# A change to a kernel

A Trainium2 kernel in raw Bass. Each change is traced through the code before it is run; then its result is given, and at the end why.

## The inputs

From the reference program:

~~~python
kernel_name = 'mk_decoder_postln_d4_seqx_r4_c4b520'
~~~

The reference program's inputs, by name, type and shape:

~~~text
x: float32 [8, 256, 256]
ctx_1024: float32 [8, 77, 256]
L0_attn_qkv_w: float32 [256, 768]
L0_attn_qkv_b: float32 [768]
L0_attn_w1_write: float32 [256, 64]
L0_attn_w2_write: float32 [256, 64]
L0_attn_w1_read: float32 [256, 64]
L0_attn_w2_read: float32 [256, 64]
L0_attn_kv_geo_w: float32 [256, 512]
L0_attn_out_w: float32 [256, 256]
L0_attn_out_b: float32 [256]
L0_attn_kv_gate: float32 []
L0_attn_mem_scale: float32 [16]
L0_attn_decay_logits: float32 [16]
L0_xattn_ln1_w: float32 [256]
L0_xattn_ln1_b: float32 [256]
L0_xattn_ln2_w: float32 [256]
L0_xattn_ln2_b: float32 [256]
L0_xattn_Wq: float32 [256, 1024]
L0_xattn_Wkv: float32 [256, 2048]
L0_xattn_Wo: float32 [1024, 256]
L0_ffn_router_w: float32 [256, 8]
L0_ffn_w1: float32 [8, 256, 256]
L0_ffn_w2: float32 [8, 256, 256]
L0_ffn_shared_gate_up: float32 [256, 512]
L0_ffn_shared_down: float32 [256, 256]
L0_ffn_shared_gate_w: float32 [256, 1]
L1_attn_Wq: float32 [256, 256]
L1_attn_bq: float32 [256]
L1_attn_Wk: float32 [256, 256]
L1_attn_bk: float32 [256]
L1_attn_Wv: float32 [256, 256]
L1_attn_bv: float32 [256]
L1_xattn_ln1_g: float32 [256]
L1_xattn_ln1_b: float32 [256]
L1_xattn_ln2_g: float32 [256]
L1_xattn_ln2_b: float32 [256]
L1_xattn_Wq: float32 [256, 1024]
L1_xattn_Wkv: float32 [256, 2048]
L1_xattn_Wo: float32 [1024, 256]
L1_ffn_expert_sel: float32 [16, 256]
L1_ffn_keys: float32 [16, 256, 64]
L1_ffn_values: float32 [16, 64, 256]
L1_ffn_route_scale: float32 [1]
L2_attn_Wq_w: float32 [256, 256]
L2_attn_Wq_b: float32 [256]
L2_attn_Wk_w: float32 [256, 256]
L2_attn_Wk_b: float32 [256]
L2_attn_Wv_w: float32 [256, 256]
L2_attn_Wv_b: float32 [256]
L2_attn_Wo_w: float32 [256, 256]
L2_attn_Wo_b: float32 [256]
L2_xattn_Wq: float32 [256, 256]
L2_xattn_bq: float32 [256]
L2_xattn_Wk: float32 [256, 256]
L2_xattn_bk: float32 [256]
L2_xattn_Wv: float32 [256, 256]
L2_xattn_bv: float32 [256]
L2_xattn_Wp: float32 [256, 256]
L2_xattn_bp: float32 [256]
L2_ffn_rhs: float32 [256, 256]
L3_attn_W_in: float32 [1024, 256]
L3_attn_b_in: float32 [1024]
L3_attn_W_gate: float32 [512, 256]
L3_attn_b_gate: float32 [512]
L3_attn_W_out: float32 [256, 512]
L3_attn_b_out: float32 [256]
L3_attn_A_log: float32 [512, 16]
L3_attn_B_mat: float32 [512, 16]
L3_attn_C_mat: float32 [512, 16]
L3_attn_D_vec: float32 [512]
L3_xattn_Wq: float32 [256, 256]
L3_xattn_bq: float32 [256]
L3_xattn_Wk: float32 [256, 256]
L3_xattn_bk: float32 [256]
L3_xattn_Wv: float32 [256, 256]
L3_xattn_bv: float32 [256]
L3_xattn_Wo: float32 [256, 256]
L3_xattn_bo: float32 [256]
L3_ffn_gate_w: float32 [256, 8]
L3_ffn_w1: float32 [8, 256, 1024]
L3_ffn_w2: float32 [8, 1024, 256]
~~~

## The kernel

This version passes the check below. Parts that the changes do not touch are left out, as marked.

~~~python
from collections import namedtuple
from contextlib import ExitStack
import numpy as np
import concourse.bass as bass
from concourse import mybir
F32 = mybir.dt.float32
BF16 = mybir.dt.bfloat16
I32 = mybir.dt.int32
U32 = mybir.dt.uint32
ALU = mybir.AluOpType
ACT = mybir.ActivationFunctionType
AX = mybir.AxisListType
P = 128
B = 8
T = 256
D = 256
C = D // P
TT = T // P
# ... lines 19 to 26 left out
BANK = 512
W_COLS = 9984
DH16 = D // H
HB = 64
# ... lines 31 to 51 left out
CONST = columns([("ident", 128), ("causal", 128), ("causal_t", 128), ("block", 128), ("tri", 128), ("ones", 128),
                 ("steps", 256), ("past", 256), ("iota", 16), ("neg_half", 16), ("half", 64), ("row", 1),
                 ("head", HT), ("line_head", H), ("even", 1), ("odd", 1), ("sel", 3 * H)])
# ... lines 55 to 61 left out
PACK = [
    columns([("wq", C * D), ("bq", C), ("nat", C * 1024), ("nat_b", 512), ("write1", C * 192), ("write2", C * 192),
             ("read", C * 384), ("wo", C * D), ("bo", D), ("mem_scale", H), ("decay", H), ("kv_gate", 1), ("decay_rows", 3)]),
# ... lines 65 to 80 left out
def tail_dve(nc, S, dve, meanwhile=None):
    for tt in range(TT):
        nc.vector.bn_stats(S.bst[:, tt, :], S.ysb[:, tt, :])
    dve.drain()
    for tt in range(TT):
        last = nc.vector.bn_aggr(S.mv[:, tt, :], S.bst[:, tt, :])
# ... lines 87 to 93 left out
    for tt in range(TT):
        last = nc.vector.tensor_scalar(S.yn[:, tt, :], S.ysb[:, tt, :], S.mv[:, tt, 0:1], S.rstd[:, tt:tt + 1],
# ... lines 96 to 110 left out
def tail_pe(nc, S, pe, slot):
    pe.wait_ge(S.yn_ready_pe, 1)
    pe.sem_inc(S.yn_ready_pe, -1)
    for c in range(C):
        for tt in range(TT):
            last = nc.tensor.transpose(S.O[:, slot, (c * TT + tt) * P:(c * TT + tt + 1) * P],
                                       S.yn[:, tt, c * P:(c + 1) * P], S.ident)
    last.then_inc(S.yt_full, 1)
def tail_act(nc, S, act, slot, b):
# ... lines 120 to 122 left out
    nc.scalar.activation(S.x_t[:, :, bass.ds(b * T, T)],
                         S.O[:, slot, :].rearrange("p (c t) -> p c t", c=C), ACT.Copy).then_inc(S.o_free[slot], 1)
def pool_residual(nc, S, pool, b, bias=None):
# ... lines 126 to 134 left out
def dve_output(nc, S, dve, slot, meanwhile=None):
# ... lines 136 to 139 left out
    nc.vector.tensor_tensor(S.ysb[:], S.O[:, slot, :].rearrange("p (t d) -> p t d", t=TT), S.xres[:], ALU.add)\
# ... lines 141 to 144 left out
    sp.wait_ge(S.xc_free, 1)
    sp.sem_inc(S.xc_free, -1)
    sp.dma_start(S.xc[:, :, 1:1 + T], S.x_t[:, :, bass.ds(b * T, T)]).then_inc(S.xc_ready, 16)
def prefetch(nc, S, sp, k):
    if k < len(PACK):
        n = sum(w for _, w in PACK[k].values())
        sp.dma_start(S.arena[k % 2][:, 0:n], S.packs[k]).then_inc(S.weights_ready[k], 16)
Marks = namedtuple("Marks", "setup pads v_sb v_full k_full k_sb k_dma q_full q_sb q_dma s_full max_done neg_full neg_sb "
                            "neg_dma st_full exp_done pv_full attn_ready y_full yn_ready yt_full xt_done ln_stat "
# ... lines 154 to 160 stand in the diff
def cross16(nc, S, k, scale):
    W, TB, M = S.arena[k % 2], PACK[k], S.marks
    used = sum(n for _, n in TB.values())
    NK = B * CTX
    with ExitStack() as ctx:
        def sb(name, shape, dt=F32):
            return ctx.enter_context(nc.sbuf_tensor(f"{name}_{k}", shape, dt))
        v2 = W[:, used:used + B * H * 32].rearrange("p (b h m) -> p b h m", b=B, h=H)
        k_pad = W[:, used + B * H * 32:used + B * H * 32 + 4 * NK].rearrange("p (c n) -> p c n", c=4)
# ... lines 170 to 180 left out
        def bank(j):
            return S.R[:, j // 2, j % 2 * BANK:(j % 2 + 1) * BANK]
# ... lines 183 to 205 left out
        def _(pe):
# ... lines 207 to 216 left out
            def keys(t):
                for at, n in ((0, BANK), (BANK, NK - BANK)):
                    for c in range(C):
                        last = nc.tensor.matmul(S.R[:, t, at:at + n], wk[:, c, t * P:(t + 1) * P],
# ... lines 221 to 248 left out
            def maxima_transposed(b):
                pe.wait_ge(M.max_done, 2 * b + 2)
                pe.wait_ge(M.q_sb, min(b + 2, B))
                for qt in range(TT):
                    last = nc.tensor.transpose(S_q[0:H, qt * P:(qt + 1) * P], neg_max[:, qt, :], S.ident)
# ... lines 254 to 269 left out
            def product(b, t):
# ... lines 271 to 276 left out
                for s in range(2):
                    for j in range(4):
                        nc.tensor.matmul(S_num[32 * j:32 * j + 32, t * T:(t + 1) * T], v2[0:CTX, b, 8 * t + 2 * j + s, :],
                                         prob_t[0:CTX, t, j, s, :], start=(s == 0), stop=(s == 1), skip_group_check=True)
# ... lines 281 to 284 left out
                if t == 1:
                    last.then_inc(M.pv_full, 1)
# ... lines 287 to 339 left out
        def _(act):
# ... lines 341 to 347 left out
            def exps(b, t):
                act.wait_ge(M.st_full, 2 * b + t + 1)
                nc.scalar.activation(prob_t[0:CTX, t, :, :, :].rearrange("p j s q -> p (j s q)"),
                                     S.R[0:CTX, :, :].rearrange("p a n -> p (a n)"), ACT.Exp).then_inc(M.exp_done, 1)
            def maxima(b):
                act.wait_ge(M.neg_full, b + 1)
                nc.scalar.activation(neg_t[:], S_q[0:H, 0:T], ACT.Copy).then_inc(M.neg_sb, 1)
# ... lines 355 to 359 left out
            act.wait_ge(M.setup, 1)
            queries(0)
            for t in range(C):
                act.wait_ge(M.k_full, t + 1)
                nc.scalar.activation(k_nat[:, t, :], S.R[:, t, 0:NK], ACT.Identity, bias=bk[:, t:t + 1]).then_inc(M.k_sb, 1)
# ... lines 365 to 382 left out
        def _(dve):
# ... lines 384 to 390 left out
            def quotient(b):
                dve.wait_ge(M.pv_full, b + 1)
# ... lines 393 to 414 left out
            nc.vector.tensor_scalar(bq_s[:], part(W, TB, "bq"), scale, None, ALU.mult).then_inc(M.setup, 1)
# ... lines 416 to 465 left out
def causal16(nc, S, k, scale):
    W, TB, M = S.arena[k % 2], PACK[k], S.marks
    used = sum(n for _, n in TB.values())
    with ExitStack() as ctx:
        def sb(name, shape, dt=F32):
            return ctx.enter_context(nc.sbuf_tensor(f"{name}_{k}", shape, dt))
# ... lines 472 to 513 left out
        def _(pe):
# ... lines 515 to 540 left out
            def scores(b, f):
# ... lines 542 to 559 left out
                for j in range(4):
                    last = nc.tensor.matmul(bank(j).rearrange("p (m n) -> p m n", m=m)[:, :, n - P:n], S.ident_b,
                                            causal.unsqueeze(1).to_broadcast([P, m, P]), start=False, stop=True,
                                            skip_group_check=True)
# ... lines 564 to 573 left out
            def scores_t(b, f):
# ... lines 575 to 582 left out
                for i, c in enumerate(range(4) if f == 2 else (2 * f, 2 * f + 1)):
                    for j in range(4):
                        nc.tensor.matmul(bank(j)[:, i * n:(i + 1) * n], k_pad[32 * j:32 * j + 17, b % 3, c, kt * P:(kt + 1) * P],
                                         q_pad[32 * j:32 * j + 17, b % 3, c, kt * P:T], start=(i == 0), stop=False,
                                         skip_group_check=True)
                m = BANK // n
                for j in range(4):
                    last = nc.tensor.matmul(bank(j).rearrange("p (m n) -> p m n", m=m)[:, :, 0:P], S.ident_b,
                                            causal_t.unsqueeze(1).to_broadcast([P, m, P]), start=False, stop=True,
                                            skip_group_check=True)
                last.then_inc(M.st_full, 1)
            def product(b, t, kt):
# ... lines 595 to 611 left out
                if kt == 1 and t == 1:
                    last.then_inc(M.pv_full, 1)
# ... lines 614 to 686 left out
        def _(act):
            bk_even, bk_odd = part(W, TB, "bk_even"), part(W, TB, "bk_odd")
            even, odd = part(S.const, CONST, "even"), part(S.const, CONST, "odd")
# ... lines 690 to 705 left out
            def exps(b, f):
                act.wait_ge(M.st_full, 3 * b + f + 1)
                nc.scalar.activation(prob_t[:, f, :], S.R[:].rearrange("p a n -> p (a n)"), ACT.Exp).then_inc(M.exp_done, 1)
            def maxima(b):
                act.wait_ge(M.neg_full, b + 1)
                nc.scalar.activation(neg_t[:], S_y[0:H, 0:T], ACT.Copy).then_inc(M.neg_sb, 1)
# ... lines 712 to 716 left out
            act.wait_ge(M.setup, 1)
# ... lines 718 to 741 left out
        def _(dve):
# ... lines 743 to 759 left out
            def quotient(b):
                dve.wait_ge(M.pv_full, b + 1)
# ... lines 762 to 784 left out
            nc.vector.tensor_scalar(bq_s[:], part(W, TB, "bq"), scale, None, ALU.mult).then_inc(M.setup, 1)
# ... lines 786 to 830 left out
def block16(nc, S, k, scale):
    W, TB, M = S.arena[k % 2], PACK[k], S.marks
    used = sum(n for _, n in TB.values())
    with ExitStack() as ctx:
        def sb(name, shape, dt=F32):
            return ctx.enter_context(nc.sbuf_tensor(f"{name}_{k}", shape, dt))
# ... lines 837 to 873 left out
        def _(pe):
# ... lines 875 to 940 left out
            def product(b):
# ... lines 942 to 945 left out
                for t in range(C):
                    for qt in range(TT):
                        at = (t * TT + qt) * HB
                        for s in range(2):
                            for blk in range(2):
                                keys_of = slice(blk * HB, (blk + 1) * HB)
                                for j in range(4):
                                    nc.tensor.matmul(S.O[32 * j:32 * j + 32, blk, at:at + HB],
                                                     v2[keys_of, b % 3, qt, 8 * t + 2 * j + s, :],
                                                     prob_t[keys_of, j, qt, 2 * t + s, :], start=(s == 0), stop=(s == 1),
                                                     skip_group_check=True)
                for t in range(C):
                    for qt in range(TT):
                        at = T + (t * TT + qt) * HB
                        for s in range(2):
                            for blk in range(2):
                                keys_of = slice(blk * HB, (blk + 1) * HB)
                                for j in range(4):
                                    last = nc.tensor.matmul(S.O[32 * j:32 * j + 32, blk, at:at + HB], ones2[keys_of, s, :],
                                                            prob_t[keys_of, j, qt, 2 * t + s, :], start=(s == 0), stop=(s == 1),
                                                            skip_group_check=True)
                last.then_inc(M.pv_full, 1)
# ... lines 968 to 1026 left out
        def _(act):
            bk_even, bk_odd = part(W, TB, "bk_even"), part(W, TB, "bk_odd")
            even, odd = part(S.const, CONST, "even"), part(S.const, CONST, "odd")
# ... lines 1030 to 1049 left out
            def maxima(b):
                act.wait_ge(M.neg_full, b + 1)
                nc.scalar.activation(neg_t[:], S_y[0:H, 0:T], ACT.Copy).then_inc(M.neg_sb, 1)
# ... lines 1053 to 1057 left out
            act.wait_ge(M.setup, 1)
# ... lines 1059 to 1077 left out
        def _(dve):
# ... lines 1079 to 1095 left out
            def quotient(b):
                dve.wait_ge(M.pv_full, b + 1)
# ... lines 1098 to 1123 left out
            nc.vector.tensor_scalar(bq_s[:], part(W, TB, "bq"), scale, None, ALU.mult).then_inc(M.setup, 1)
# ... lines 1125 to 1158 left out
def geometry16(nc, S, k, scale):
    W, TB, M = S.arena[k % 2], PACK[k], S.marks
    spare = S.arena[(k + 1) % 2]
    used = sum(n for _, n in TB.values())
    ROWS, RT = 112, 3
# ... lines 1164 to 1170 left out
    with ExitStack() as ctx:
        def sb(name, shape, dt=F32):
            return ctx.enter_context(nc.sbuf_tensor(f"{name}_{k}", shape, dt))
# ... lines 1174 to 1187 left out
        state = scratch(RT * T).rearrange("p (j t) -> p j t", j=RT)
# ... lines 1189 to 1236 left out
        def _(pe):
# ... lines 1238 to 1323 left out
            def scores(b, f):
# ... lines 1325 to 1342 left out
                for j in range(4):
                    last = nc.tensor.matmul(bank(j).rearrange("p (m n) -> p m n", m=m)[:, :, n - P:n], S.ident_b,
                                            causal.unsqueeze(1).to_broadcast([P, m, P]), start=False, stop=True,
                                            skip_group_check=True)
# ... lines 1347 to 1353 left out
            def scores_t(b, f):
# ... lines 1355 to 1362 left out
                for i, c in enumerate(range(4) if f == 2 else (2 * f, 2 * f + 1)):
                    for j in range(4):
                        nc.tensor.matmul(bank(j)[:, i * n:(i + 1) * n], k_pad[32 * j:32 * j + 17, b % 3, c, kt * P:(kt + 1) * P],
                                         q_pad[32 * j:32 * j + 17, b % 3, c, kt * P:T], start=(i == 0), stop=False,
                                         skip_group_check=True)
                m = BANK // n
                for j in range(4):
                    last = nc.tensor.matmul(bank(j).rearrange("p (m n) -> p m n", m=m)[:, :, 0:P], S.ident_b,
                                            causal_t.unsqueeze(1).to_broadcast([P, m, P]), start=False, stop=True,
                                            skip_group_check=True)
                last.then_inc(M.st_full, 1)
            def product(b, t, kt):
# ... lines 1375 to 1391 left out
                if kt == 1 and t == 1:
                    last.then_inc(M.pv_full, 1)
# ... lines 1394 to 1464 left out
        def _(act):
            even, odd = part(S.const, CONST, "even"), part(S.const, CONST, "odd")
# ... lines 1467 to 1473 left out
            def line_parts(i, w, tt):
                if (i, f"l{'wr'[w]}{tt}") in line_at:
                    line_full()
                    nc.scalar.activation(lines[:, tt, w, :], S_q[:, 0:384], ACT.Copy).then_inc(M.qb_done, 1)
            def geometric(i, tt):
                if tt == 0 and (i, "ng0") in mixed_at:
                    mixed_full()
                    nc.scalar.activation(geo[:, 0, :, :].rearrange("p a n -> p (a n)"), S_y, ACT.Copy).then_inc(M.yb_done, 1)
                if tt == 1 and (i, "ng1") in line_at:
                    line_full()
                    nc.scalar.activation(geo[:, 1, :, :].rearrange("p a n -> p (a n)"), S_q, ACT.Copy).then_inc(M.qb_done, 1)
            def memory(i):
                if (i, "mem") in mixed_at:
                    mixed_full()
                    nc.scalar.activation(gate.rearrange("p t h -> p (t h)"), S_y[:, 0:TT * H], ACT.Exp, scale=-1.0).then_inc(M.yb_done, 1)
# ... lines 1489 to 1508 left out
            def exps(b, f):
                act.wait_ge(M.st_full, 3 * b + f + 1)
                nc.scalar.activation(prob_t[:, f, :], S.R[:].rearrange("p a n -> p (a n)"), ACT.Exp).then_inc(M.exp_done, 1)
            def maxima(b):
                mixed_full()
                nc.scalar.activation(neg_t[:], S_y[0:H, 0:T], ACT.Copy).then_inc(M.yb_done, 1)
# ... lines 1515 to 1521 left out
            nc.scalar.activation(lam_rows[:], part(W, TB, "decay_rows"), ACT.Exp, scale=-1.0).then_inc(M.lam_exp, 1)
            act.wait_ge(M.setup, 1)
# ... lines 1524 to 1548 left out
        def _(dve):
# ... lines 1550 to 1555 left out
            def unit_lines(b):
                dve.wait_ge(M.qb_done, done(LINE_JOBS, line_at, "lr1", b))
                flat = prods.rearrange("p t w n -> p (t w) n")
                halves = lines.rearrange("p t w n -> p (t w) n")
# ... lines 1560 to 1572 left out
                nc.vector.tensor_tensor(unit, line, norm2.unsqueeze(2).to_broadcast([P, TT * 2 * H, 6]), ALU.mult).then_inc(M.line_ready, 1)
# ... lines 1574 to 1582 left out
            def gated(b):
# ... lines 1584 to 1610 left out
            def quotient(b):
                dve.wait_ge(M.pv_full, b + 1)
# ... lines 1613 to 1636 left out
            nc.vector.tensor_scalar(bq_s[:], part(W, TB, "bq"), scale, None, ALU.mult).then_inc(M.setup, 1)
# ... lines 1638 to 1721 left out
def perceiver(nc, S, k):
    W, TB, M = S.arena[k % 2], PACK[k], S.marks
    spare = S.arena[(k + 1) % 2]
# ... lines 1725 to 1743 left out
    with ExitStack() as ctx:
        def sb(name, shape, dt=F32):
            return ctx.enter_context(nc.sbuf_tensor(f"{name}_{k}", shape, dt))
# ... lines 1747 to 1915 left out
        def _(act):
# ... lines 1917 to 1949 left out
            def evacuate(g):
                m, qt = g // TT, g % TT
                act.wait_ge(M.t_full, g + 1)
                nc.scalar.activation(prob_t[:, m % 2, 1, :, qt * P:(qt + 1) * P],
                                     S.T[:, 1, 0:3 * P].rearrange("p (c q) -> p c q", c=3), ACT.Copy).then_inc(M.pt_act, 1)
            def spread(m):
                act.wait_ge(M.o_full, m + 1)
                nc.scalar.activation(recb[:, m % 2, :], S_o[:, T:2 * T], ACT.Copy).then_inc(M.recb_sb, 1)
# ... lines 1958 to 1981 left out
        def _(dve):
            done = [0]
            def job(name, b, bank, mark):
# ... lines 1985 to 1989 left out
                else:
                    nc.vector.tensor_tensor(S.ysb[:, i, :], bank[:, 0:D], S.x_nat[:, b * TT + i, :], ALU.add).then_inc(mark, 1)
# ... lines 1992 to 2168 left out
def moe_silu(nc, S, k):
    W, TB = S.arena[k % 2], PACK[k]
    E, FC, NT = 8, 2, B * TT
    with ExitStack() as ctx:
        def sb(name, shape, dt=F32):
            return ctx.enter_context(nc.sbuf_tensor(f"{name}_{k}", shape, dt))
# ... lines 2175 to 2177 left out
        top = sb("top", [P, NT, 8])
# ... lines 2179 to 2191 left out
        def _(pe):
# ... lines 2193 to 2205 left out
            def outputs(src, w, slot):
# ... lines 2207 to 2245 left out
        def _(act):
# ... lines 2247 to 2253 left out
            def silu(e):
                act.wait_ge(S.h_full, 1)
                act.sem_inc(S.h_full, -1)
                if e < E:
                    act.wait_ge(S.hid_free, 1)
                    act.sem_inc(S.hid_free, -1)
                    nc.scalar.activation(hid[:, e % 2, :], S.R[:, e % 2, 0:FC * T], ACT.Silu).then_inc(S.r_free[e % 2], 1)
                    act.drain().then_inc(S.h_ready, 1)
                else:
                    nc.scalar.activation(sg[:], S.R[:, e % 2, 0:FC * T], ACT.Silu).then_inc(S.r_free[e % 2], 1)
# ... lines 2264 to 2278 left out
        def _(dve):
# ... lines 2280 to 2286 left out
            nc.vector.tensor_tensor(prob[:], logits[:, :, 0:E], total[:].unsqueeze(2).to_broadcast(each), ALU.subtract).then_inc(S.o_free[0], 1)
# ... lines 2288 to 2299 left out
            def batch(b):
# ... lines 2301 to 2316 left out
                nc.vector.tensor_tensor(sg[:], sg[:], S.R[:, (E + 1) % 2, 0:FC * T], ALU.mult).then_inc(S.r_free[(E + 1) % 2], 1)
# ... lines 2318 to 2332 left out
def moe_relu(nc, S, k):
# ... lines 2334 to 2336 left out
    with ExitStack() as ctx:
        def sb(name, shape, dt=F32):
            return ctx.enter_context(nc.sbuf_tensor(f"{name}_{k}", shape, dt))
        prob = sb("prob", [P, NT, E])
        top = sb("top", [P, NT, 8])
# ... lines 2342 to 2357 left out
        def _(pe):
# ... lines 2359 to 2372 left out
            def outputs():
# ... lines 2374 to 2408 left out
        def _(act):
            act.wait_ge(S.max_ready, 1)
            act.sem_inc(S.max_ready, -1)
            nc.scalar.activation(prob[:], prob[:], ACT.Exp, scale=-1.0).then_inc(S.p_ready, 1)
            def hidden_transposed():
                for tt in range(TT):
                    for j in range(2):
                        act.wait_ge(S.at_full, 1)
                        act.sem_inc(S.at_full, -1)
                        nc.scalar.activation(hid_t[:, 4 * j:4 * j + 4, tt * P:(tt + 1) * P],
                                             S.T[:, j, :].rearrange("p (c t) -> p c t", c=4), ACT.Copy).then_inc(S.t_free[j], 1)
# ... lines 2420 to 2468 left out
def int8_product(nc, S, k):
    W, TB = S.arena[k % 2], PACK[k]
    with ExitStack() as ctx:
        def sb(name, shape, dt=F32):
            return ctx.enter_context(nc.sbuf_tensor(f"{name}_{k}", shape, dt))
# ... lines 2474 to 2488 left out
        def _(pe):
# ... lines 2490 to 2493 left out
            for kc in range(C):
                for nb in range(C):
                    last = nc.tensor.transpose(S.O[:, 0, kc * D + nb * P:kc * D + (nb + 1) * P], rhs_i[:, nb, kc * P:(kc + 1) * P], S.ident)
# ... lines 2497 to 2499 left out
            for nb in range(C):
                last = nc.tensor.transpose(S.O[:, 1, nb * P:(nb + 1) * P], col_wide[:, nb, :], S.ident)
            last.then_inc(S.at_full, 1)
            def product():
# ... lines 2504 to 2507 left out
                for c in range(C):
                    for tt in range(TT):
                        last = nc.tensor.transpose(S.O[:, 0, (c * TT + tt) * P:(c * TT + tt + 1) * P], lhs_i[:, tt, c * P:(c + 1) * P], S.ident)
# ... lines 2511 to 2528 left out
        def _(act):
            act.wait_ge(S.at_full, 1)
            act.sem_inc(S.at_full, -1)
            nc.scalar.activation(rhs_q[:].rearrange("p c n -> p (c n)"), S.O[:, 0, :], ACT.Copy).then_inc(S.o_free[0], 1)
            act.wait_ge(S.at_full, 1)
            act.sem_inc(S.at_full, -1)
            nc.scalar.activation(rhs_scale[:], S.O[:, 1, 0:D], ACT.Copy).then_inc(S.o_free[1], 1)
            act.drain().then_inc(S.setup_act, 1)
            def rows():
                act.wait_ge(S.at_full, 1)
                act.sem_inc(S.at_full, -1)
                nc.scalar.activation(lhs_q[:].rearrange("p c t -> p (c t)"), S.O[:, 0, :], ACT.Copy).then_inc(S.o_free[0], 1)
            rows()
            with act.Fori(0, B - 1) as b:
                rows()
# ... lines 2544 to 2546 left out
        def _(dve):
            def quantise(out, x, scale, inv):
                nc.vector.tensor_reduce(scale[:], x, AX.X, ALU.max, apply_absolute_value=True)
                dve.drain()
                nc.vector.tensor_scalar(scale[:], scale[:], 1e-12, 1.0 / INT8_MAX, ALU.max, ALU.mult)
                dve.drain()
                nc.vector.reciprocal(inv[:], scale[:])
# ... lines 2554 to 2560 left out
            def rows(b):
                quantise(lhs_i, S.x_nat[:, bass.ds(b * TT, TT), :], row_scale, row_inv).then_inc(S.q_full, 1)
            def output(b, meanwhile=None):
                dve.wait_ge(S.y_full, 1)
                dve.sem_inc(S.y_full, -1)
                for tt in range(TT):
                    last = nc.vector.scalar_tensor_tensor(S.ysb[:, tt, :], S.O[:, 0, tt * D:(tt + 1) * D], row_scale[:, tt:tt + 1],
# ... lines 2568 to 2570 left out
                nc.vector.tensor_tensor(S.ysb[:], S.ysb[:], S.x_nat[:, bass.ds(b * TT, TT), :], ALU.add)
# ... lines 2572 to 2575 left out
            for nb in range(C):
                nc.vector.tensor_copy(col_wide[:, nb, :], col_scale[:, nb:nb + 1].to_broadcast([P, P]))
# ... lines 2578 to 2580 left out
            rows(0)
            with dve.Fori(0, B - 1) as b:
                output(b, lambda: rows(b + 1))
            output(B - 1)
        @block.gpsimd
        def _(pool):
            with pool.Fori(0, B) as b:
                tail_pool(nc, S, pool, b)
SCAN_GROUPS = ((0, BANK), (BANK, 2 * BANK), (3 * BANK, BANK))
def selective_scan(nc, S, k):
# ... lines 2591 to 2597 stand in the diff
        def sb(name, shape, dt=F32):
# ... lines 2599 to 2614 stand in the diff
            return scan[:, ct, at:at + n]
        def matrix(name, ct):
            return of(name, ct).rearrange("p (c n) -> p c n", c=C)
        def width(i):
            return SCAN_GROUPS[UNITS[i][0]][1]
        def batches(g):
            at, n = SCAN_GROUPS[g]
            return range(at // T, (at + n) // T)
        def step_of(b):
            for g in range(len(SCAN_GROUPS)):
                if b in batches(g):
                    return (g + 1) * CT * NS + 3 + 4 * (b - batches(g)[0])
# ... lines 2627 to 2630 left out
        def job_psum(i, name):
            n = width(i)
# ... lines 2633 to 2639 left out
        def _(pe):
            wout = part(W, TB, "wout", CT)
            jobs = [0]
            def project(i, name):
                g, ct = UNITS[i]
                first, n = SCAN_GROUPS[g]
                if name == "x" and n == BANK:
                    if jobs[0] > 1:
                        pe.wait_ge(M.qb_done, jobs[0] - 1)
                elif jobs[0]:
                    pe.wait_ge(M.qb_done, jobs[0])
                w, psum = matrix("w" + name, ct), job_psum(i, name)
                for ch in range(n // BANK):
                    for c in range(C):
                        last = nc.tensor.matmul(psum[:, ch * BANK:(ch + 1) * BANK], w[:, c, :],
                                                S.x_t[:, c, first + ch * BANK:first + (ch + 1) * BANK],
                                                start=(c == 0), stop=(c == C - 1))
                last.then_inc(M.qa_full, 1)
# ... lines 2658 to 2679 stand in the diff
                if b == batches(g)[0]:
                    pe.wait_ge(M.prod_done, CT * (g + 1))
                if b >= 1:
                    pe.wait_ge(M.y_read, b if b < B - 1 else b - 1)
                for tt in range(TT):
                    y = out_bank(b)[:, tt * D:(tt + 1) * D]
                    for c in range(CT):
                        nc.tensor.matmul(y, gated[:, g % 2, c, at + tt * P:at + (tt + 1) * P], wout[:, c, :],
                                         start=(c == 0), stop=False)
                    last = nc.tensor.matmul(y, part(S.const, CONST, "ones")[0:1, :], part(W, TB, "bo")[0:1, :],
                                            start=False, stop=True)
                last.then_inc(M.y_full, 1)
            def transposed(b):
                pe.wait_ge(M.yn_ready, b + 1)
                if 1 <= b < B - 1:
                    pe.wait_ge(M.xt_done, b)
                for c in range(C):
                    for tt in range(TT):
                        last = nc.tensor.transpose(turn_bank(b)[:, (c * TT + tt) * P:(c * TT + tt + 1) * P],
# ... lines 2699 to 2722 stand in the diff
            transposed(B - 1)
            settle(pe, M.setup, 1)
            settle(pe, M.qb_done, jobs[0])
# ... lines 2726 to 2731 stand in the diff
            settle(pe, M.xt_done, B)
        @block.scalar
        def _(act):
            jobs = [0]
            def evacuated(i, name, dst, func):
                g, ct = UNITS[i]
                jobs[0] += 1
                act.wait_ge(M.qa_full, jobs[0])
                nc.scalar.activation(dst, job_psum(i, name), func, bias=of("b" + name, ct)).then_inc(M.qb_done, 1)
            def deltas(i):
                evacuated(i, "d", delta[:, i % 2, 0:width(i)], ACT.Relu)
            def inputs(i):
                evacuated(i, "x", xp[:, i % 2, 0:width(i)], ACT.Identity)
                act.drain().then_inc(M.x_done, 1)
            def gates(i):
                g, ct = UNITS[i]
                evacuated(i, "g", gated[:, g % 2, ct, 0:width(i)], ACT.Sigmoid)
                act.drain().then_inc(M.g_done, 1)
            def decays(i, n):
                g, ct = UNITS[i]
                q = i * NS + n
                if q >= DEEP:
                    act.wait_ge(M.state_done, q - DEEP + 1)
                nb = width(i) // T
                nc.scalar.activation(decay[:, q % DEEP, 0:width(i)].rearrange("p (b t) -> p b t", b=nb)[:, :, 1:T],
# ... lines 2757 to 2770 stand in the diff
            act.drain()
            nc.scalar.activation(neg_a[:], neg_a[:], ACT.Copy, scale=-1.0)
            deltas(0)
            inputs(0)
            act.wait_ge(M.setup_bc, 1)
            for i in range(len(UNITS)):
                g, ct = UNITS[i]
                for n in range(NS):
                    decays(i, n)
# ... lines 2780 to 2800 stand in the diff
            def weighted(i):
                n = width(i)
                dve.wait_ge(M.qb_done, 3 * i + 2)
                nc.vector.tensor_tensor(u[:, i % 2, 0:n], xp[:, i % 2, 0:n], delta[:, i % 2, 0:n], ALU.mult)
# ... lines 2805 to 2820 stand in the diff
                nc.vector.tensor_tensor(ysb[:, b % 2, :, :], out_bank(b).rearrange("p (t d) -> p t d", t=TT),
                                        S.x_nat[:, b * TT:(b + 1) * TT, :], ALU.add).then_inc(M.y_read, 1)
                dve.drain()
                for tt in range(TT):
                    nc.vector.bn_stats(S.bst[:, tt, :], ysb[:, b % 2, tt, :])
                dve.drain()
                for tt in range(TT):
                    last = nc.vector.bn_aggr(S.mv[:, tt, :], S.bst[:, tt, :])
                last.then_inc(M.ln_stat, 1)
            def normalised(b):
                dve.wait_ge(M.rstd_ready, b + 1)
                for tt in range(TT):
# ... lines 2833 to 2858 stand in the diff
                    if q in norms:
                        normalised(norms[q])
            product(len(UNITS) - 1)
            for b in (B - 2, B - 1):
                residual(b)
                normalised(b)
            settle(dve, M.exp_done, STEPS)
            settle(dve, M.state_used, STEPS)
            settle(dve, M.pv_full, len(UNITS))
            settle(dve, M.g_done, len(UNITS))
# ... lines 2869 to 2879 left out
def moe_capacity(nc, S, k, out):
# ... lines 2881 to 2888 left out
    with ExitStack() as ctx:
        def sb(name, shape, dt=F32):
            return ctx.enter_context(nc.sbuf_tensor(f"{name}_{k}", shape, dt))
        prob = sb("prob", [P, NT, E3])
        total = sb("total", [P, NT])
        top = sb("top", [P, NT, 8])
# ... lines 2895 to 2904 left out
        spare = sb("spare", [P, NT])
        to_f = sb("to_f", [P, NT])
        to = sb("to", [P, NT], U32)
# ... lines 2908 to 2921 left out
        def _(sp):
# ... lines 2923 to 2925 left out
            def rows(e, s):
# ... lines 2927 to 2939 left out
            for s in range(2):
                rows(s, s)
            with sp.Fori(0, E3 // 2 - 1) as pair:
                e = pair * 2
                for s in range(2):
                    rows(e + (2 + s), s)
# ... lines 2946 to 3027 left out
        def _(act):
# ... lines 3029 to 3031 left out
            def transposes(s):
                for c in range(C):
                    act.wait_ge(S.at_full, 1)
                    act.sem_inc(S.at_full, -1)
                    nc.scalar.activation(xe_t[:, c, :], S.T[:, c, 0:CAP], ACT.Copy).then_inc(S.t_free[c], 1)
                act.sem_inc(S.xe_free[s], 1)
            def expert(e, s, last_one=False):
# ... lines 3039 to 3051 left out
                nc.scalar.activation(ye[0:n, s, 2, :], S.O[0:n, 1, 0:D], ACT.Copy).then_inc(S.o_free[1], 1)
# ... lines 3053 to 3069 left out
        def _(dve):
# ... lines 3071 to 3081 left out
            nc.vector.tensor_tensor(prob[:], logits, total[:].unsqueeze(2).to_broadcast([P, NT, E3]), ALU.subtract).then_inc(S.o_free[0], 1)
# ... lines 3083 to 3099 left out
            nc.vector.tensor_tensor(one_hot[:], iota[:, 0:E3].unsqueeze(1).to_broadcast([P, NT, E3]),
                                    index_f[:, :, 0:1].to_broadcast([P, NT, E3]), ALU.is_equal).then_inc(S.h_ready, 1)
# ... lines 3102 to 3192 left out
def decoder(nc, dram, layers=range(12)):
    with ExitStack() as ctx:
        S = Shared()
        def sb(name, shape, dt=F32):
            return ctx.enter_context(nc.sbuf_tensor(name, shape, dt))
        def sem(name):
            return ctx.enter_context(nc.semaphore(name))
        def sems(name, n=2):
            return [sem(f"{name}{i}") for i in range(n)]
        S.max_ready = sem("max_ready")
        S.p_ready = sem("p_ready")
        S.o_full = sem("o_full")
        S.q_full = sem("q_full")
        S.v_full = sem("v_full")
        S.v_full_act = sem("v_full_act")
        S.h_full = sem("h_full")
        S.h_full_up = sem("h_full_up")
        S.y_full = sem("y_full")
        S.at_full = sem("at_full")
        S.yt_full = sem("yt_full")
        S.ln_stat = sem("ln_stat")
        S.ln_rstd = sem("ln_rstd")
        S.yn_ready_pe = sem("yn_ready_pe")
        S.yn_ready_pool = sem("yn_ready_pool")
        S.yn_free = sem("yn_free")
        S.x_ready = sem("x_ready")
        S.xres_ready = sem("xres_ready")
        S.xres_free = sem("xres_free")
        S.xc_ready = sem("xc_ready")
        S.xc_free = sem("xc_free")
        S.setup_act = sem("setup_act")
        S.setup_dve = sem("setup_dve")
        S.hid_free = sem("hid_free")
        S.h_ready = sem("h_ready")
        S.sg_ready = sem("sg_ready")
        S.sh_ready = sem("sh_ready")
        S.zeros_ready = sem("zeros_ready")
        S.slots_clear = sem("slots_clear")
        S.to_ready = sem("to_ready")
        S.scattered = sem("scattered")
        S.dispatched = sem("dispatched")
        S.combined = sem("combined")
        S.gathered = sems("gathered", 4)
        S.ye_free = sem("ye_free")
        S.ye_ready = sem("ye_ready")
        S.out_stored = sem("out_stored")
        S.r_free = sems("r_free")
        S.t_free = sems("t_free")
        S.o_free = sems("o_free")
        S.ew_ready = sems("ew_ready")
        S.ew_free = sems("ew_free")
        S.xe_ready = sems("xe_ready")
        S.xe_free = sems("xe_free")
        S.ye_stored = sems("ye_stored")
        S.weights_ready = sems("weights_ready", len(PACK))
        S.marks = Marks(*[sem(f"a_{name}") for name in Marks._fields])
        loaded = ctx.enter_context(nc.semaphore("loaded"))
        set_up = ctx.enter_context(nc.semaphore("set_up"))
        S.x_nat = sb("x_nat", [P, B * TT, D])
        S.x_pad = sb("x_t", [P, C, N + 1])
        S.x_t = S.x_pad[:, :, 0:N]
        S.ctx_t = sb("ctx_t", [P, C, B * CTX])
        S.const = sb("const", [P, sum(n for _, n in CONST.values())])
        S.masks = sb("masks", [P, 3, P], BF16)
        ident_b = sb("ident_b", [P, P], BF16)
        S.arena = [sb(f"arena{i}", [P, W_COLS]) for i in range(2)]
        S.xc = sb("xc", [P, C, 1 + T])
        S.xres = sb("xres", [P, TT, D])
        S.ysb = sb("ysb", [P, TT, D])
        S.yn = sb("yn", [P, TT, D])
        S.bst = sb("bst", [P, TT, 6])
        S.mv = sb("mv", [P, TT, 2])
        S.rstd = sb("rstd", [P, TT])
        S.ident = part(S.const, CONST, "ident")
        S.ident_b = ident_b[:]
        S.R = ctx.enter_context(nc.psum_tensor("R", [P, 2, 2 * BANK], F32))
        S.T = ctx.enter_context(nc.psum_tensor("T", [P, 2, BANK], F32))
        S.O = ctx.enter_context(nc.psum_tensor("O", [P, 2, BANK], F32))
        S.packs = [dram[f"pack{i}"] for i in range(len(PACK))]
        S.ctx_dram, S.w1_dram, S.w2_dram = dram["ctx"], dram["w1"], dram["w2"]
        S.xe_dram = nc.dram_tensor("slots_in", (E3 * CAP + N, D), F32, kind="Internal").ap()
        S.ye_dram = nc.dram_tensor("slots_out", (E3 * CAP + 1, D), F32, kind="Internal").ap()
# ... lines 3275 to 3322 left out
def pack_inputs(i):
# ... lines 3324 to 3327 left out
    def cols(v):
# ... lines 3329 to 3406 left out
~~~

## The check

Each version is built for the chip and then run in the instruction-level simulator with its race detector on. The run must end, and the outputs must be finite and agree with the reference within bounds. A version can fail by a data race, a semaphore race, a deadlock, NaN or inf, wrong values, a read of memory that it has not written, or a refusal by the build. The simulator fills memory that was never written with NaN and refuses most reads of bytes that still belong to an earlier tile.

## Change 1, to the kernel above

~~~diff
--- before.py
+++ after.py
@@ -154,7 +154,7 @@
                             "rstd_ready xres_ready y_read c_in c_stat c_rstd cn_ready cnt_sb first_done x_done xa_full "
                             "xd_full t_full pt_dve pt_act o_full rec_ready rows_ready recb_sb lat_stat lat_rstd lat_ready spare_free qb_done yb_done qa_full qd_full ya_full "
                             "yd_full feat_ready kg_ready line_ready lam_exp "
-                            "setup_bc g_done prod_done state_done state_used diag_done")
+                            "setup_bc g_done prod_done state_done state_used diag_done odd_full odd_sb")
 def settle(engine, mark, total):
     engine.wait_ge(mark, total)
     engine.sem_inc(mark, -total)
@@ -2591,7 +2591,7 @@
     W, TB, M = S.arena[k % 2], PACK[k], S.marks
     spare = S.arena[(k + 1) % 2]
     used = sum(n for _, n in TB.values())
-    CT, NS, DEEP, WIDE = 4, 16, 3, 2 * BANK
+    CT, NS, DEEP, HELD, WIDE = 4, 16, 3, 6, 2 * BANK
     UNITS = [(g, ct) for g in range(len(SCAN_GROUPS)) for ct in range(CT)]
     STEPS = len(UNITS) * NS
     with ExitStack() as ctx:
@@ -2599,16 +2599,19 @@
             return ctx.enter_context(nc.sbuf_tensor(f"{name}_{k}", shape, dt))
         decay = W[:, used:used + DEEP * WIDE].rearrange("p (s n) -> p s n", s=DEEP)
         u = W[:, used + DEEP * WIDE:used + (DEEP + 2) * WIDE].rearrange("p (s n) -> p s n", s=2)
-        top = W_COLS - (DEEP + 2) * WIDE
-        state = spare[:, top:top + DEEP * WIDE].rearrange("p (s n) -> p s n", s=DEEP)
-        xp = spare[:, top + DEEP * WIDE:W_COLS].rearrange("p (s n) -> p s n", s=2)
+        top = W_COLS - HELD * WIDE
+        state = spare[:, top:W_COLS].rearrange("p (s n) -> p s n", s=HELD)
+        xp = sb("xp", [P, 2, WIDE])
+        odd = sb("odd", [P, WIDE])
         delta = sb("delta", [P, 2, WIDE])
         gated = sb("gated", [P, 2, CT, WIDE])
         neg_a = sb("neg_a", [P, CT, NS])
         bc = sb("bc", [P, CT, NS])
-        diag = sb("diag", [P, CT, NS, P])
+        diag = sb("diag", [P, CT, NS, HB])
         skip = sb("skip", [P, CT, P])
-        ysb = spare[:, top - 2 * TT * D:top].rearrange("p (s t d) -> p s t d", s=2, t=TT)
+        ysb = sb("ysb_own", [P, 2, TT, D])
+        swap = sb("swap", [P, P])
+        halves = sb("halves", [P, HB])
         scan = part(W, TB, "scan", CT)
         def of(name, ct):
             at, n = SCAN[name]
@@ -2658,22 +2661,33 @@
                 jobs[0] += 1
             def skipped(i):
                 g, ct = UNITS[i]
-                if i >= 2:
-                    pe.wait_ge(M.prod_done, i - 1)
+                if i >= 1:
+                    pe.wait_ge(M.prod_done, i)
                 pe.wait_ge(M.x_done, i + 1)
                 for ch in range(width(i) // BANK):
-                    nc.tensor.matmul(S.R[:, i % 2, ch * BANK:(ch + 1) * BANK], skip[:, ct, :],
-                                     xp[:, i % 2, ch * BANK:(ch + 1) * BANK], start=True, stop=False)
+                    nc.tensor.matmul(S.R[:, 0, ch * BANK:(ch + 1) * BANK], skip[:, ct, :],
+                                     xp[:, i % 2, ch * BANK:(ch + 1) * BANK], start=True, stop=False, skip_group_check=True)
             def summed(i, n):
                 g, ct = UNITS[i]
                 q = i * NS + n
                 if n == 0 and 0 < i < CT:
                     pe.wait_ge(M.diag_done, i)
-                pe.wait_ge(M.state_done, q + 1)
+                pe.wait_ge(M.state_done, q + 2)
                 for ch in range(width(i) // BANK):
-                    last = nc.tensor.matmul(S.R[:, i % 2, ch * BANK:(ch + 1) * BANK], diag[:, ct, n, :],
-                                            state[:, q % DEEP, ch * BANK:(ch + 1) * BANK], start=False, stop=(n == NS - 1))
-                last.then_inc(M.state_used, 1)
+                    cols = slice(ch * BANK, (ch + 1) * BANK)
+                    for a in range(2):
+                        for h in range(2):
+                            rows, to = slice(h * HB, (h + 1) * HB), (h + a) % 2 * HB
+                            last = nc.tensor.matmul(S.R[to:to + HB, a, cols], diag[rows, ct, n + a, :],
+                                                    state[rows, (q + a) % HELD, cols], start=(a == 1 and n == 0),
+                                                    stop=False, skip_group_check=True)
+                last.then_inc(M.state_used, 2)
+            def swapped(i):
+                pe.wait_ge(M.odd_sb, i + 1)
+                for ch in range(width(i) // BANK):
+                    cols = slice(ch * BANK, (ch + 1) * BANK)
+                    last = nc.tensor.matmul(S.R[:, 0, cols], swap[:], odd[:, cols], start=False, stop=True, skip_group_check=True)
+                last.then_inc(M.pv_full, 1)
             def output(b):
                 g = 0 if b in batches(0) else 1 if b in batches(1) else 2
                 at = (b - batches(g)[0]) * T
@@ -2699,24 +2713,24 @@
                                                    S.x_nat[:, b * TT + tt, c * P:(c + 1) * P], S.ident)
                 last.then_inc(M.yt_full, 1)
             outputs = {step_of(b): b for b in range(B - 2)}
-            turns = {step_of(b) + 5: b for b in range(B - 2)}
+            turns = {step_of(b) + 8: b for b in range(B - 2)}
             pe.wait_ge(S.weights_ready[k], 16)
             for name in "dxg":
                 project(0, name)
             pe.wait_ge(M.setup, 1)
             for i in range(len(UNITS)):
                 skipped(i)
-                for n in range(NS):
+                for n in range(0, NS, 2):
                     summed(i, n)
-                    q = i * NS + n
-                    if n == NS - 1:
-                        pe.drain().then_inc(M.pv_full, 1)
-                    if i + 1 < len(UNITS) and n in (1, 4, 7):
-                        project(i + 1, {1: "d", 4: "x", 7: "g"}[n])
+                    q = i * NS + n + 1
+                    if i + 1 < len(UNITS) and n in (0, 2, 6):
+                        project(i + 1, {0: "d", 2: "x", 6: "g"}[n])
                     if q in outputs:
                         output(outputs[q])
                     if q in turns:
                         transposed(turns[q])
+                pe.drain().then_inc(M.odd_full, 1)
+                swapped(i)
             output(B - 2)
             output(B - 1)
             transposed(B - 2)
@@ -2726,6 +2740,7 @@
             settle(pe, M.x_done, len(UNITS))
             settle(pe, M.diag_done, CT - 1)
             settle(pe, M.state_done, STEPS)
+            settle(pe, M.odd_sb, len(UNITS))
             settle(pe, M.prod_done, len(UNITS))
             settle(pe, M.y_read, B)
             settle(pe, M.yn_ready, B)
@@ -2757,14 +2772,17 @@
                                      delta[:, i % 2, 0:width(i)].rearrange("p (b t) -> p b t", b=nb)[:, :, 1:T], ACT.Exp,
                                      scale=neg_a[:, ct, n:n + 1]).then_inc(M.exp_done, 1)
             def diagonal(ct, n):
-                last = nc.scalar.activation(diag[:, ct, n, :], S.ident, ACT.Identity, scale=bc[:, ct, n:n + 1])
+                last = nc.scalar.activation(diag[:, ct, n, :], halves[:], ACT.Identity, scale=bc[:, ct, n:n + 1])
                 if n == NS - 1:
                     last.then_inc(M.diag_done, 1)
+            def odd_part(i):
+                act.wait_ge(M.odd_full, i + 1)
+                nc.scalar.activation(odd[:, 0:width(i)], S.R[:, 1, 0:width(i)], ACT.Copy).then_inc(M.odd_sb, 1)
             def transposed(b):
                 act.wait_ge(M.yt_full, b + 1)
                 nc.scalar.activation(S.x_t[:, :, b * T:(b + 1) * T], turn_bank(b).rearrange("p (c t) -> p c t", c=C), ACT.Copy)\
                     .then_inc(M.xt_done, 1)
-            turns = {step_of(b) + 10: b for b in range(B - 2)}
+            turns = {step_of(b) + 12: b for b in range(B - 2)}
             act.wait_ge(S.weights_ready[k], 16)
             at, _ = SCAN["a_log"]
             nc.scalar.activation(neg_a[:], scan[:, :, at:at + NS], ACT.Exp)
@@ -2780,21 +2798,25 @@
                     q = i * NS + n
                     if i == 0 and n == 3:
                         gates(0)
+                    if i >= 1 and n == 3:
+                        odd_part(i - 1)
                     if i + 1 < len(UNITS):
-                        if n == 6:
+                        if n == 9:
                             deltas(i + 1)
-                        if n == 9:
+                        if n == 10:
                             inputs(i + 1)
-                        if n == 12:
+                        if n == 13:
                             gates(i + 1)
                     if i + 1 < CT:
                         diagonal(i + 1, n)
                     if q in turns:
                         transposed(turns[q])
+            odd_part(len(UNITS) - 1)
             transposed(B - 2)
             transposed(B - 1)
             settle(act, M.setup_bc, 1)
             settle(act, M.qa_full, jobs[0])
+            settle(act, M.odd_full, len(UNITS))
             settle(act, M.yt_full, B)
         @block.vector
         def _(dve):
@@ -2805,16 +2827,16 @@
             def scanned(i, n):
                 q = i * NS + n
                 dve.wait_ge(M.exp_done, q + 1)
-                if q >= DEEP:
-                    dve.wait_ge(M.state_used, q - DEEP + 1)
-                nc.vector.tensor_tensor_scan(state[:, q % DEEP, 0:width(i)], decay[:, q % DEEP, 0:width(i)],
+                if q >= HELD:
+                    dve.wait_ge(M.state_used, q - HELD + 1)
+                nc.vector.tensor_tensor_scan(state[:, q % HELD, 0:width(i)], decay[:, q % DEEP, 0:width(i)],
                                              u[:, i % 2, 0:width(i)], 0.0, ALU.mult, ALU.add).then_inc(M.state_done, 1)
             def product(i):
                 g, ct = UNITS[i]
                 n = width(i)
                 dve.wait_ge(M.pv_full, i + 1)
                 dve.wait_ge(M.g_done, i + 1)
-                nc.vector.tensor_tensor(gated[:, g % 2, ct, 0:n], gated[:, g % 2, ct, 0:n], S.R[:, i % 2, 0:n], ALU.mult)\
+                nc.vector.tensor_tensor(gated[:, g % 2, ct, 0:n], gated[:, g % 2, ct, 0:n], S.R[:, 0, 0:n], ALU.mult)\
                     .then_inc(M.prod_done, 1)
             def residual(b):
                 dve.wait_ge(M.y_full, b + 1)
@@ -2833,26 +2855,29 @@
                     last = nc.vector.tensor_scalar(S.x_nat[:, b * TT + tt, :], ysb[:, b % 2, tt, :], S.mv[:, tt, 0:1],
                                                    S.rstd[:, tt:tt + 1], ALU.subtract, ALU.mult)
                 last.then_inc(M.yn_ready, 1)
-            outputs = {step_of(b) + 2: b for b in range(B - 2)}
-            norms = {step_of(b) + 4: b for b in range(B - 2)}
+            outputs = {step_of(b) + 5: b for b in range(B - 2)}
+            norms = {step_of(b) + 7: b for b in range(B - 2)}
             dve.wait_ge(S.weights_ready[k], 16)
             b_at, c_at = SCAN["b"][0], SCAN["c0"][0]
             nc.vector.tensor_tensor(bc[:], scan[:, :, b_at:b_at + NS], scan[:, :, c_at:c_at + NS], ALU.mult)
+            nc.vector.tensor_tensor(halves[:], S.ident[:, 0:HB], S.ident[:, HB:P], ALU.add)
             dve.drain().then_inc(M.setup_bc, 1)
             nc.vector.memset(decay.rearrange("p s (b t) -> p (s b) t", t=T)[:, :, 0:1], 0.0)
             for ct in range(CT):
                 nc.vector.tensor_scalar(skip[:, ct, :], S.ident, of("d", ct), None, ALU.mult)
-            nc.vector.tensor_tensor(diag[:, 0, :, :], S.ident.unsqueeze(1).to_broadcast([P, NS, P]),
-                                    bc[:, 0, :].unsqueeze(2).to_broadcast([P, NS, P]), ALU.mult).then_inc(M.setup, 1)
+            nc.vector.tensor_copy(swap[:, 0:HB], S.ident[:, HB:P])
+            nc.vector.tensor_copy(swap[:, HB:P], S.ident[:, 0:HB])
+            nc.vector.tensor_tensor(diag[:, 0, :, :], halves[:].unsqueeze(1).to_broadcast([P, NS, HB]),
+                                    bc[:, 0, :].unsqueeze(2).to_broadcast([P, NS, HB]), ALU.mult).then_inc(M.setup, 1)
             weighted(0)
             dve.drain()
             for i in range(len(UNITS)):
                 for n in range(NS):
                     scanned(i, n)
                     q = i * NS + n
-                    if n == 1 and i >= 1:
+                    if n == 3 and i >= 1:
                         product(i - 1)
-                    if n == 10 and i + 1 < len(UNITS):
+                    if n == 13 and i + 1 < len(UNITS):
                         weighted(i + 1)
                     if q in outputs:
                         residual(outputs[q])
~~~

### Trace

1. The hunks in order.
- Marks gains `odd_full` and `odd_sb`.
- `HELD = 6`; `state` gets six slots in `spare`. `xp` and `ysb` move to tensors of their own. `odd`, `swap` and `halves` are new. `diag` narrows from 128 to 64 columns.
- PE: `skipped` always writes `S.R[:, 0]`. `summed` takes two states, with 64x64 tiles into R0 and R1, and increments `state_used` by 2. `swapped` is new. Projects move to n = 0, 2, 6 and turns to +8. `odd_sb` is settled.
- ACT: `diagonal` reads `halves`. `odd_part` is new, at n = 3. deltas/inputs/gates move to 9/10/13, turns to +12. `odd_full` is settled.
- DVE: scans use `HELD`; `product` reads R0 at n = 3. residual/norm move to +5/+7. Setup writes `halves` and `swap`. `weighted(i+1)` moves from n = 10 to n = 13.

2. Is the arithmetic right? `halves[p, m]` is 1 where m = p mod 64. For a=0, rows 0-63 go to 0-63 and rows 64-127 to 64-127. For a=1 the halves cross into R1. `swap[p, m]` is 1 where p = (m+64) mod 128, so `swapped` brings them back and adds them to R0. The sum is skip, eight even states and eight odd states. Right.

3. Do the PSUM flags hold? In R0, `skipped` starts all four quadrants and everything later has `start=False`. In R1 at n=0, h=0 starts partitions 64-127 and h=1 starts 0-63. The Trainium skill's PSUM page clears only the bank times the quadrants written, so neither start destroys the other half. Closed.

4. Can row tiles collide? Within R0, quadrants 0-1 come only from row tile 0 and quadrants 2-3 only from row tile 64. In R1 the pairing is crossed but fixed. No bank x quadrant gets two different 64-row tiles. The full-height skip and swap matmuls use every row group. Operands start at partitions 0 or 64, equal for both inputs, and the outputs start at 0 or 64. Closed.

5. Do ACT or DVE meet PE on a bank? `pe.drain().then_inc(M.odd_full, 1)` precedes the ACT read of R1, and PE waits `odd_sb` i+1 before `swapped`. DVE reads R0 after `pv_full`, and `skipped(i)` waits `prod_done` i. `odd` is rewritten only after a later `odd_full`, which follows the swap matmul. Closed.

6. Space. `top` is 9984 - 6144 = 3840. Formerly top was 4864 and `ysb` reached down to 3840. The floor in `spare` is unchanged. New local bytes: xp 8192, odd 4096, ysb 4096, swap 512, halves 256, less 16384 for diag: +768. The total cannot be formed, since CTX and HT stand in omitted lines.

7. Slot reuse of `state`. Scan q waits `state_used >= q - 5`, so state q-6 has been used. PE adds 2 per pair: 12 units x 8 pairs x 2 = 192 = STEPS. The skill's overview says compute semaphores increment by 1; whether 2 on a matmul is refused, it does not say beyond that. A small risk remains.

8. Can the queues deadlock? After the pair (0,1) PE projects d; after (2,3) it projects wide x and waits for deltas at ACT n=9. `decays(i,9)` needs `state_done` 16i+7, so scan n=6, which needs `state_used` 16i+1. PE has given 16i+4. Project g after n=6 waits for inputs at ACT n=10, which needs scan n=7, with `state_used` 16i+2. Closed.

9. The unit boundary. PE in `swapped(i-1)` waits for ACT at (i,3), which needs scan (i,0), with `state_used` 16i-5; PE has given 16i. DVE reaches scan (i,3), needing 16i-2, then `product(i-1)`. Then `skipped(i)` passes. Closed.

10. Are all output steps met by PE's odd q? `step_of` gives 67, 71, 131, 135, 139, 143; turns 75, 79, 139, 143, 147, 151: all odd. At 143, `output(5)` waits `y_read` 5, which is residual(4) at DVE 144. Scan 144 needs `state_used` 139; PE has given 144. ACT's transposed(2) at 143 has `yt_full` 3 from PE at 139. At 79, PE's transposed(1) waits `xt_done` 1 from ACT at 79, which needs `state_done` 77. Scan 76 needs 71. Closed.

11. Are `xp`, `delta` and `gated` overwritten too early? ACT's inputs(i+1) follows `qa_full` of a project issued after `skipped(i)`, and the skill has matmuls complete in order. delta's older readers are ACT's own decays and a `weighted` long finished. gates(8) at q=125 follows outputs 0 and 1 at 67 and 71. Closed.

12. Who orders `u`? `weighted(i+1)` writes `u[:, (i+1) % 2]` on DVE and has no drain and no increment. `scanned(i+1, 0)` reads it on the same engine. Only the waits of the scan can order the two. The scan at q = 16(i+1) waits `exp_done >= q+1`. That decay waited `state_done >= q - DEEP + 1` = 16i+14, so scan (i,13) is complete. Its other wait is `state_used >= 16i+11`, met by the pair (10,11), which needs only `state_done` 16i+12.

13. Before the change `weighted` stood after scan 10, so completion of scan 13 covered it. Now the order is `scanned(i, 13)`, then `weighted(i+1)`, then scans 14 and 15, then the reader. The semaphore chain proves only scan 13, which is ahead of the write. For i=0: write of `u[:, 1]` after q=13, read at q=16, `state_done` proven to 14. One short.

14. Does anything else close it? Drains in residual occur only from q=72 on. Nothing drains in units 0 to 3. Scan (1,0)'s `exp_done` 17 has no other DVE-side ancestor: ACT's gates(1) at n=13 waits for PE's g, whose latest `state_done` wait is 8. Scan (1,1) would be covered, since its decay needs 15; scan (1,0) is not.

15. Would the chip read stale data? The skill's Vector page says a same-engine read-after-write needs a semaphore, though one intervening DVE op removed the measured effect. Two scans intervene here, so the values probably come out right. A detector that goes by waits and drains still sees an unordered pair. The code's own `weighted(0)` followed by `dve.drain()` fits that reading.

16. Other setup: `halves` is written before the drain with `setup_bc`, which ACT waits for; `swap` precedes the `setup` increment on DVE. `odd_full` and `odd_sb` settle at 12 each. Closed.

17. Weighing: tiling, flags, slots and queue order hold. The one pair left open is `weighted(i+1)` at n = 13 against `scanned(i+1, 0)`, unordered on every schedule at the first boundary. The forecast is a data race on `u`, with passing possible if the detector accepts same-engine order across intervening instructions.

Verdict before the run: it fails with a data race (chance of passing: 41 in 100).

### Result

The version failed with a data race.

~~~text
RaceCondition: Single-core race (core 0)
READ(arena1) without proper synchronization with prior op WRITE(arena1) which is DVE instruction #2441, but this READ is only synchronized with DVE instructions through #2440.
Prior Instruction I-23656 : DVE TensorTensor wait:S[a_qb_done]>=5 out=[dt.float32@arena1_set+8656:[[9984, 128], [1, 512]]] in=[dt.float32@xp_9_set+1024:[[2048, 128], [1, 512]], dt.float32@delta_9_set+1024:[[2048, 128], [1, 512]]] op=AluOpType.mult 
Current Instruction I-23665 : DVE TensorScalarPtr wait:S[a_state_used]>=11 out=[dt.float32@arena0_set+7936:[[9984, 128], [1, 512]]] in=[dt.float32@arena1_set+5584:[[9984, 128], [1, 512]], 0, dt.float32@arena1_set+8656:[[9984, 128], [1, 512]]] op0=AluOpType.mult reverse0=False op1=AluOpType.add reverse1=False apply_transpose=False is_tensor_scalar_addr=False is_scalar_tensor_tensor=True is_tensor_tensor_scan=True negate_second_output=False  update:S[a_state_done]++1
~~~

## Trying a fix

Steps 12 to 14 found this fault. The writer's `a_qb_done` >= 5 marks `weighted(1)`, #2441; the reader's `a_state_used` >= 11 marks scan 16. Completion is proven only through scan 13, #2440. The repair must place the write before scan 13, as `n == 12` does.

~~~diff
--- before.py
+++ after.py
@@ -2878,5 +2878,5 @@
                     if n == 3 and i >= 1:
                         product(i - 1)
-                    if n == 13 and i + 1 < len(UNITS):
+                    if n == 12 and i + 1 < len(UNITS):
                         weighted(i + 1)
                     if q in outputs:
~~~

The write now precedes scan 13, whose completion decay 16(i+1) awaits through `state_done` 16i+14, so scan (i+1, 0) is ordered after it. The new wait cannot close a cycle: ACT issues `inputs(i + 1)` after decay 10, which needs only scan 8 finished, and the pair (6,7) precedes PE's g projection. Old readers of `u` are long finished. No space or count changes. The remaining risk is a second fault hidden behind this early stop, especially in left-out bank assignments. Chance of passing: 84 in 100.

The patched version passed the check.

The run confirms that the order on `u` is cured and that no hidden fault shows in the simulator; the patched version was not run on a chip. Only the move to n = 13 is given up, by one step. "must place the write before scan 13" is too strong: a `dve.drain()` after `weighted(i + 1)` would also order it. "needs only scan 8 finished" is off by one: `state_done` 16i+8 needs scans up to 7.

## Why change 1 failed

The deciding rule comes from the check's message: a DVE read needs proven completion of an earlier DVE write, and issue order is not enough. Before the change `n == 10` put the `u` write ahead of scan 13, whose completion the reader's decay had waited for.

On a chip harm is unlikely (not run). The Trainium skill's Vector page measured that one intervening DVE op removes the stale read in its cases, and two scans intervene here. The page still asks for a semaphore for such a read.

The trace in hindsight. The forecast was right. Steps 12 and 13 decided it, and they hold. Also recounted and holding: the proof of scan 14 only from q = 17, the first residual drain at q = 72, and the +768 bytes. Step 15's doubt, whether the detector accepts same-engine order across two intervening scans, is settled: it does not. Step 7's doubt about the increment of 2, together with the deadlock, PSUM and space questions of steps 3 to 10, is settled for this build and simulator by the patched version, which passed. No deciding step rested on left-out lines.

To carry over. When a write is moved later in a DVE loop and its same-engine reader has no drain before it, count which earlier DVE instruction the reader's cross-engine waits prove complete. The write must stand at or before that instruction, or a drain or a wait that proves the write complete must stand between it and the reader.
